# Perceiver block: cross-attention, self-attention and a routed expert layer

A Trainium2 kernel in raw Bass, and a series of changes to it. Each change is traced through the code, then its result is given.

The kernel runs its stages in turn: query projection, cross-attention over context chunks, a merge with self projection, self-attention, and a mixture of eight experts. Each stage writes one instruction stream per engine it uses and orders the streams with counting semaphores. In `self_attention`, `STEPS` is 8 (two batches times four head groups of four heads), and the sync engine loads stacked high and low parts of keys and queries into the slots of `kst` and `qst`. During step n, TensorE computes score tiles for step n + 1 (`peak`), whose row maxima VectorE reduces, while ScalarE exponentiates the 16 shifted score tiles of step n into `prob`. GpSimd adds pairs of `prob` tiles for the denominators, TensorE accumulates values in `ps_o`, and VectorE multiplies by the reciprocal before the result is stored.

## The inputs

The reference program's inputs, by name, type and shape:

~~~text
x: float32 [2, 512, 512]
ctx_1024: float32 [2, 8192, 512]
L0_xattn_Wq: float32 [512, 512]
L0_xattn_bq: float32 [512]
L0_xattn_Wk: float32 [512, 512]
L0_xattn_bk: float32 [512]
L0_xattn_Wv: float32 [512, 512]
L0_xattn_bv: float32 [512]
L0_xattn_Wo: float32 [512, 512]
L0_xattn_bo: float32 [512]
L0_attn_Wq: float32 [512, 512]
L0_attn_Wk: float32 [512, 512]
L0_attn_Wv: float32 [512, 512]
L0_attn_Wu: float32 [512, 512]
L0_attn_bu: float32 [512]
L0_ffn_router_w: float32 [512, 8]
L0_ffn_router_b: float32 [8]
L0_ffn_expert_w: float32 [8, 512, 512]
L0_ffn_expert_b: float32 [8, 512]
~~~

## The kernel

This version passes the check below. Parts that the changes do not touch are left out, as marked.

~~~python
from contextlib import ExitStack
import concourse.bass as bass
from concourse import mybir
F32 = mybir.dt.float32
F32R = mybir.dt.float32r
ALU = mybir.AluOpType
ACT = mybir.ActivationFunctionType
AX_X = mybir.AxisListType.X
P = 128
B = 2
T = 512
D = 512
DT = D // P
H = 16
HD = D // H
HG = P // HD
G = H // HG
KC = 512
KT = KC // P
TT = T // P
SCALE = float(HD) ** -0.5
EPS = 1e-5
STACK = 3 * HD
NT = B * TT
E = 8
ROWS = STACK + HG
BIG = 1e30
def fp(ap):
    return ap.bitcast(F32)
class Norm:
    def __init__(self, nc, ctx, tag, x, ident):
        sb = lambda name, shape, dt=F32: ctx.enter_context(nc.sbuf_tensor(f"{tag}_{name}", shape, dt))
        sem = lambda name: ctx.enter_context(nc.semaphore(f"{tag}_{name}"))
        self.x, self.ident = x, ident
        self.ps = ctx.enter_context(nc.psum_tensor(f"{tag}_ps_turn", [P, 2, 512], F32))
# ... lines 36 to 41 left out
    def vector_1_stats(self, dve, i):
        dve.bn_stats(self.stats[:, i, :], self.x[:, i, :]).then_inc(self.vector_steps, 1)
# ... lines 44 to 49 left out
    def scalar_3_root(self, act):
        act.wait_ge(self.vector_steps, 2 * NT + 1)
        act.activation(self.std[:], self.var[:], ACT.Sqrt).then_inc(self.std_done, 1)
# ... lines 53 to 78 left out
    def _tokens(self, k):
        return slice((k // DT) * T, (k // DT + 1) * T)
# ... lines 81 to 95 left out
def project_queries(nc, x, wq, bq, ident, q_split):
    with ExitStack() as ctx:
        sb = lambda name, shape, dt=F32: ctx.enter_context(nc.sbuf_tensor(name, shape, dt))
        sem = lambda name: ctx.enter_context(nc.semaphore(name))
        ps_q = ctx.enter_context(nc.psum_tensor("a_ps_q", [P, 2, 512], F32))
# ... lines 101 to 111 left out
        def _(sp):
            for b in range(B):
                sp.dma_start(xs[:, TT * b:TT * (b + 1), :], x[b].rearrange("(t p) d -> p t d", p=P)).then_inc(x_in[b], 16)
            sp.dma_start(w[:], wq).then_inc(w_in, 16)
            sp.dma_start(idn[:], ident).then_inc(c_in, 16)
            sp.dma_start(bias[:], bq).then_inc(c_in, 16)
            for m in range(B * G):
                sp.wait_ge(qh_done, m + 1)
                sp.dma_start(q_split[m // G, 0, m % G], fp(qh[:, m % 2, :])).then_inc(q_stored[m % 2], 16)
                sp.wait_ge(ql_done, m + 1)
                sp.dma_start(q_split[m // G, 1, m % G], fp(ql[:, m % 2, :])).then_inc(q_stored[m % 2], 16)
            for stored in q_stored:
                sp.wait_ge(stored, 16 * B * G)
        @block.scalar
        def _(act):
            act.wait_ge(w_in, 16)
            act.activation(wh[:], w[:], ACT.Copy).then_inc(wh_done, 1)
            norm.scalar_3_root(act)
            norm.scalar_6_hi(act)
            act.wait_ge(c_in, 32)
            for m in range(B * G):
                act.wait_ge(q_mm, m + 1)
                if m >= 2:
                    act.wait_ge(q_stored[m % 2], 32 * (m // 2))
                act.activation(qh[:, m % 2, :], ps_q[:, m % 2, :], ACT.Identity,
                               bias=bias[:, m % G:m % G + 1]).then_inc(qh_done, 1)
        @block.vector
        def _(dve):
            for i in range(NT):
                dve.wait_ge(x_in[i // TT], 16)
                norm.vector_1_stats(dve, i)
            norm.vector_2_variance(dve)
            dve.wait_ge(wh_done, 1)
            dve.tensor_tensor(wl[:], w[:], fp(wh[:]), ALU.subtract).then_inc(wl_done, 1)
            norm.vector_4_apply(dve)
            norm.vector_7_lo(dve)
            for m in range(B * G):
                dve.wait_ge(qh_done, m + 1)
                dve.scalar_tensor_tensor(ql[:, m % 2, :], ps_q[:, m % 2, :], bias[:, m % G:m % G + 1],
                                         fp(qh[:, m % 2, :]), ALU.add, ALU.subtract).then_inc(ql_done, 1)
        @block.tensor
        def _(pe):
            pe.wait_ge(c_in, 32)
            norm.tensor_5_turn(pe)
            pe.wait_ge(wl_done, 1)
            for m in range(B * G):
                b, g = m // G, m % G
                pe.wait_ge(norm.lo_done, DT * (b + 1))
                if m >= 2:
                    pe.wait_ge(ql_done, m - 1)
                exact_product(pe, ps_q[:, m % 2, :], lambda part, d: (wh, wl)[part][:, d, g * P:(g + 1) * P],
                              lambda part, d: (norm.hi, norm.lo)[part][:, d, b * T:(b + 1) * T]).then_inc(q_mm, 1)
def cross_attention(nc, ctx_t, wk, bk, wv, bv, ident, onehot, q_split, attended, CH):
    STEPS = CH * G
    NCH = B * CH
    with ExitStack() as ctx:
        sb = lambda name, shape, dt=F32: ctx.enter_context(nc.sbuf_tensor(name, shape, dt))
        sem = lambda name: ctx.enter_context(nc.semaphore(name))
        bank = lambda name, n=1: ctx.enter_context(nc.psum_tensor(name, [P, n, 512], F32))
# ... lines 171 to 212 left out
        def _(sp):
# ... lines 214 to 222 left out
            def stack_k(k, slot, par, free=None):
# ... lines 224 to 231 left out
                for j in range(HG):
                    rows = slice(HD * j, HD * (j + 1))
                    sp.dma_start(fp(kst[2 * HD:STACK, slot, j, :]), fp(knl[rows, par, :])).then_inc(kst_in[par], 16)
            stack_k(0, 0, 0)
            stack_k(1, 1, 1)
            stack_k(2, 2, 0)
            with sp.Fori(0, B) as b:
                for g in range(G):
                    for q, part in enumerate((0, 1, 0)):
                        src = q_split[bass.ds(b, 1), part, g].rearrange("o (j r) t -> r (o j) t", j=HG)
                        sp.dma_start(fp(qst[HD * q:HD * (q + 1), g]), src).then_inc(qst_in, 16)
                with sp.Fori(0, CH // 2) as c2:
                    for u in range(2):
                        for g in range(G):
                            C = b * CH + c2 * 2 + u
                            N = C * G + g
# ... lines 248 to 259 left out
        def _(act):
            act.wait_ge(c_in, 96)
            act.activation(wkh[:], prob[:, 0], ACT.Copy).then_inc(w_split, 1)
            act.activation(wvh[:], prob[:, 1], ACT.Copy).then_inc(w_split, 1)
            act.activation(idr[:], idn[:], ACT.Copy).then_inc(w_split, 1)
            for g in range(G):
                act.activation(kst[STACK:P, g], psum4[STACK:P], ACT.Copy).then_inc(w_split, 1)
            def split_hi(C, half):
                act.wait_ge(raw_in, 16 * C + 16)
                s = slice(2 * half, 2 * half + 2)
                act.activation(chi[:, s, :], raw[:, s, :], ACT.Copy).then_inc(ctx_hi, 1)
            def k_evac(k, proj, g, par, loaded=None):
                act.wait_ge(proj_mm, proj)
# ... lines 273 to 275 left out
            def v_evac(t, par, proj, pv=None):
# ... lines 277 to 279 left out
                act.copy(val[:, par, t, :], ps_p[:, 0, :]).then_inc(v_copied, 1)
            def shift_copy(M, g):
                act.wait_ge(shift_mm, M + 1)
                act.activation(qst[STACK:ROWS, g, 0], ps_x[STACK:ROWS, 0, :],
                               ACT.Copy).then_inc(shift_in, 1)
            def scale_exp(M):
                act.wait_ge(drop_made, M + 1)
                act.wait_ge(scale_made, M + 1)
                act.activation(scale_t[:], drop[:].rearrange("p (t j) -> p t j", t=TT).unsqueeze(3).to_broadcast(
                    [P, TT, HG, HD]), ACT.Exp, scale=SCALE).then_inc(scale_made, 1)
            def exps(N, b, t, heads):
                for j in heads:
# ... lines 292 to 294 left out
                    act.wait_ge(score_mm, 16 * N + 4 * t + j + 1)
                    act.activation(prob[:, t, j, :], ps_s[:, j % 2, :], ACT.Exp, scale=SCALE).then_inc(exp_done, 1)
            split_hi(0, 0)
            split_hi(0, 1)
# ... lines 299 to 302 left out
            with act.Fori(0, B) as b:
                shift_copy(b * (STEPS + 1), 0)
                scale_exp(b * (STEPS + 1))
                with act.Fori(0, CH // 2) as c2:
                    for u in range(2):
                        for g in range(G):
                            C = b * CH + c2 * 2 + u
                            N = C * G + g
                            exps(N, b, 0, range(4))
                            act.wait_ge(scale_mm, N + 1)
                            act.wait_ge(scaled, N + 1)
                            act.copy(scale_b[:], ps_x[:, 0, :]).then_inc(scale_in, 1)
                            k_evac(N + 3, n_proj(N) + 1, (g + 3) % G, (g + 1) % 2, n_stacked(C, g + 1))
                            if g == 0:
# ... lines 317 to 330 left out
        def _(dve):
            dve.memset(ones[:], 1.0).then_inc(ready, 1)
            dve.memset(val[:, 1, KT - 1], 0.0).then_inc(ready, 1)
            dve.memset(fp(nmax_w[:]), 0.0).then_inc(shift_in, 1)
            dve.memset(scale_t[:], 0.0).then_inc(scale_made, 1)
            dve.memset(nmax_new[:].bitcast(F32), BIG).then_inc(shift_in_2, 1)
            dve.memset(acc_o[:], 0.0).then_inc(o_added, 1)
            dve.memset(acc_d[:], 0.0).then_inc(d_added, 1)
            dve.memset(ps_o[:], 0.0).then_inc(pv_mm, 4)
            dve.memset(fp(nmax[:]), BIG).then_inc(nmax_kept, 1)
            dve.memset(scale_b[:], 0.0).then_inc(scaled, 1)
            dve.memset(tile_max[:], 0.0).then_inc(max_read, 16)
            dve.wait_ge(w_split, 2)
            dve.tensor_tensor(wkl[:], prob[:, 0], fp(wkh[:]), ALU.subtract).then_inc(w_split, 1)
            dve.tensor_tensor(wvl[:], prob[:, 1], fp(wvh[:]), ALU.subtract).then_inc(w_split, 1)
            dve.wait_ge(w_split, 9)
            dve.memset(prob[:], 0.0).then_inc(exp_done, 16)
            dve.memset(psum4[:], 0.0).then_inc(summed, 3)
            def split_lo(C, d):
                dve.wait_ge(ctx_hi, 2 * C + 1 + d // 2)
                dve.tensor_tensor(clo[:, d, :], raw[:, d, :], fp(chi[:, d, :]), ALU.subtract).then_inc(ctx_lo, 1)
            def k_evac(k, g, par):
                dve.wait_ge(k_hi, k + 1)
                dve.scalar_tensor_tensor(knl[:, par, :], ps_p[:, 0, :], bk_s[:, g:g + 1], fp(knh[:, par, :]),
                                         ALU.add, ALU.subtract).then_inc(k_lo, 1)
            def maxima(M, first, n):
                for k in range(first, first + n):
                    j, t = k // TT, k % TT
                    dve.wait_ge(max_mm, 16 * M + k + 1)
                    dve.tensor_reduce(tile_max[:, t, j:j + 1], ps_m[:, k % 2, :], AX_X, ALU.max,
                                      negate=True).then_inc(max_read, 1)
            def update_max(M, b, g):
# ... lines 363 to 366 left out
                dve.wait_ge(nmax_made, M + 1)
                dve.wait_ge(shift_in, M + 1)
                dve.tensor_copy(nmax_w[:, :, STACK:ROWS], fp(nmax_new[:]).rearrange("p (t j) -> p t j", t=TT)
                                ).then_inc(nmax_wide, 1)
                dve.wait_ge(scale_made, M + 1)
                dve.tensor_tensor(drop[:], fp(nmax_new[:]), fp(nmax[:, g, :]), ALU.subtract).then_inc(drop_made, 1)
                dve.wait_ge(drop_made, M + 1)
                dve.tensor_copy(nmax[:, g, :], fp(nmax_new[:])).then_inc(nmax_kept, 1)
            def shift_copy(M, g):
                dve.wait_ge(shift_in, M + 2)
                for j in range(1, HG):
                    dve.tensor_copy(qst[STACK:ROWS, g, j], fp(qst[STACK:ROWS, g, 0])).then_inc(shift_in_2, 1)
            def add_out(N, b, g):
                dve.wait_ge(pv_mm, n_pv(N, b, -1))
                dve.wait_ge(scaled, N + 1)
                dve.tensor_tensor(acc_o[:, g, :], ps_o[:, 0, :], acc_o[:, g, :], ALU.add).then_inc(o_added, 1)
            def add_den(N, b, g):
                dve.wait_ge(den_mm, N + b + 1)
                dve.tensor_tensor(acc_d[:, g, :], ps_d[:, 0, :], acc_d[:, g, :], ALU.add).then_inc(d_added, 1)
            for d in range(DT):
                split_lo(0, d)
# ... lines 388 to 390 left out
            with dve.Fori(0, B) as b:
                dve.wait_ge(nmax_kept, b * (STEPS + 2) + 1)
                dve.memset(fp(nmax[:]), BIG).then_inc(nmax_kept, 1)
                maxima(b * (STEPS + 1), 0, 16)
                update_max(b * (STEPS + 1), b, 0)
                shift_copy(b * (STEPS + 1), 0)
                with dve.Fori(0, CH // 2) as c2:
                    for u in range(2):
                        for g in range(G):
                            C = b * CH + c2 * 2 + u
                            N = C * G + g
                            M = N + b + 1
# ... lines 403 to 414 left out
                N = (b + 1) * STEPS
                add_out(N, b, G - 1)
                add_den(N, b, G - 1)
                dve.wait_ge(d_added, n_added(N, b))
                dve.reciprocal(acc_d[:], acc_d[:]).then_inc(inv_made, 1)
                dve.wait_ge(inv_made, b + 1)
                dve.tensor_tensor(acc_o[:], acc_o[:], acc_d[:], ALU.mult).then_inc(norm_mul, 1)
# ... lines 422 to 427 left out
        def _(pool):
            with pool.Fori(0, B) as b:
                with pool.Fori(0, STEPS // G) as c:
                    for g in range(G):
                        N = (b * CH + c) * G + g
                        if g == 0:
                            pool.wait_ge(nmax_kept, b * (STEPS + 2) + 2)
                        pool.wait_ge(scale_in, N + 1)
                        pool.wait_ge(d_added, n_added(N, b) - 1)
                        pool.tensor_tensor(acc_o[:, g, :], acc_o[:, g, :], scale_b[:], ALU.mult).then_inc(scaled_o, 1)
                        pool.tensor_tensor(acc_d[:, g, :], acc_d[:, g, :], scale_b[:], ALU.mult).then_inc(scaled, 1)
                        pool.wait_ge(exp_done, n_exp(N, 1, 3))
                        pool.wait_ge(den_mm, N + b + 1)
                        pool.tensor_tensor(psum4[:], prob[:, 0], prob[:, 1], ALU.add).then_inc(summed, 1)
                        for k in (1, 2):
                            pool.wait_ge(exp_done, n_exp(N, k + 1, 3))
                            pool.wait_ge(summed, n_summed(N, k))
                            pool.tensor_tensor(psum4[:], psum4[:], prob[:, k + 1], ALU.add).then_inc(summed, 1)
        @block.tensor
        def _(pe):
            pe.wait_ge(ready, 2)
            pe.wait_ge(w_split, 9)
            def project_k(part, g):
                wp, cp = ((wkh, chi), (wkh, clo), (wkl, chi))[part]
                for d in range(DT):
                    mm = pe.matmul(ps_p[:, 0, :], wp[:, d, g * P:(g + 1) * P], cp[:, d, :],
                                   start=(part == 0 and d == 0), stop=(part == 2 and d == DT - 1))
                if part == 2:
                    mm.then_inc(proj_mm, 1)
            def project_v(part, t):
                cp, wp = ((chi, wvh), (chi, wvl), (clo, wvh))[part]
                for d in range(DT):
# ... lines 460 to 463 left out
            def max_scores(M, g, k):
                j, t = k // TT, k % TT
                pe.wait_ge(max_read, n_max_read(M, k - 2))
                pe.matmul(ps_m[:, k % 2, :], qst[0:STACK, g, j, t * P:(t + 1) * P], kst[0:STACK, g, j, :],
                          start=True, stop=True).then_inc(max_mm, 1)
            def shift_rows(M):
                pe.wait_ge(nmax_wide, M + 1)
                for t in range(TT):
                    mm = pe.matmul(ps_x[:, 0, t * P:(t + 1) * P], nmax_w[:, t, :], idr[:], start=True, stop=True)
                mm.then_inc(shift_mm, 1)
            def scores(N, g, t, j):
                pe.wait_ge(exp_done, n_exp(N, t, j) - 2)
                pe.matmul(ps_s[:, j % 2, :], kst[0:ROWS, g, j, t * P:(t + 1) * P], qst[0:ROWS, g, j, :],
                          start=True, stop=True).then_inc(score_mm, 1)
            def values(N, par, g, t):
                pe.wait_ge(exp_done, n_exp(N, t, 3))
                for j in range(HG):
                    c = (g * HG + j) * HD
                    mm = pe.matmul(ps_o[j * HD:(j + 1) * HD, 0, :], val[:, par, t, c:c + HD], prob[:, t, j, :],
                                   start=(t == 0), stop=(t == KT - 1))
                mm.then_inc(pv_mm, 1)
            def denominators(N, b):
                pe.wait_ge(summed, n_summed(N - 1, 3))
                pe.wait_ge(d_added, n_added(N, b) - 1)
                for j in range(HG):
                    mm = pe.matmul(ps_d[j * HD:(j + 1) * HD, 0, :], ones[:], psum4[:, j, :], start=True, stop=True)
                mm.then_inc(den_mm, 1)
            def scale_rows(N, b):
                pe.wait_ge(scale_made, N + b + 2)
                pe.wait_ge(shift_in, N + b + 2)
                for t in range(TT):
                    mm = pe.transpose(ps_x[:, 0, t * P:(t + 1) * P], scale_t[:, t].rearrange("p j r -> p (j r)"), idn[:])
# ... lines 496 to 509 left out
            with pe.Fori(0, B) as b:
# ... lines 511 to 513 left out
                for k in range(16):
                    max_scores(M0, 0, k)
                pe.wait_ge(shift_in, M0 + 1)
                shift_rows(M0)
                pe.wait_ge(o_added, b * (STEPS + 1) + 1)
# ... lines 519 to 523 left out
                with pe.Fori(0, CH // 2) as c2:
                    for u in range(2):
                        for g in range(G):
                            C = b * CH + c2 * 2 + u
                            N = C * G + g
                            M = N + b + 1
# ... lines 530 to 535 left out
                            peak(1)
                            pe.wait_ge(shift_in, N + b + 2)
                            score(0, 0)
                            pe.wait_ge(shift_in_2, 3 * (N + b) + 2)
# ... lines 540 to 589 left out
                N = (b + 1) * STEPS
                values(N - 1, 1, G - 1, 3)
                denominators(N, b)
class Merge:
    def __init__(self, nc, ctx, tag):
        sb = lambda name, shape, dt=F32: ctx.enter_context(nc.sbuf_tensor(f"{tag}_{name}", shape, dt))
        sem = lambda name: ctx.enter_context(nc.semaphore(f"{tag}_{name}"))
        self.ps = ctx.enter_context(nc.psum_tensor(f"{tag}_ps_merge", [P, 2, 512], F32))
# ... lines 598 to 610 left out
    def scalar_2_hi(self, act):
        act.wait_ge(self.w_in, 16)
        act.activation(self.wh[:], self.w[:], ACT.Copy).then_inc(self.wh_done, 1)
        for b in range(B):
            act.wait_ge(self.o_in[b], 16)
            act.activation(self.oh[:, b], self.o[:, b], ACT.Copy).then_inc(self.oh_done, 1)
    def gpsimd_2_bias(self, pool):
        pool.wait_ge(self.bias_in, 16)
# ... lines 619 to 622 left out
    def vector_3_lo(self, dve):
        dve.wait_ge(self.wh_done, 1)
        dve.tensor_tensor(self.wl[:], self.w[:], fp(self.wh[:]), ALU.subtract).then_inc(self.wl_done, 1)
        for b in range(B):
            dve.wait_ge(self.oh_done, b + 1)
            dve.tensor_tensor(self.ol[:, b], self.o[:, b], fp(self.oh[:, b]), ALU.subtract).then_inc(self.ol_done, 1)
    def tensor_4_product(self, pe):
        pe.wait_ge(self.wl_done, 1)
        for i in range(NT):
# ... lines 632 to 635 left out
            exact_product(pe, self.ps[:, i % 2, :], lambda part, d: (self.oh, self.ol)[part][:, b, d, t * P:(t + 1) * P],
                          lambda part, d: (self.wh, self.wl)[part][:, d, :]).then_inc(self.mm, 1)
    def vector_5_add(self, dve, i):
        dve.wait_ge(self.mm, i + 1)
# ... lines 640 to 642 left out
def project_self(nc, x, attended, wo, bo, w_qkv, cos, sin, ident, x1, qk_split, v_out):
    with ExitStack() as ctx:
        sb = lambda name, shape, dt=F32: ctx.enter_context(nc.sbuf_tensor(name, shape, dt))
        sem = lambda name: ctx.enter_context(nc.semaphore(name))
        idn = sb("c_id", [P, P])
        merge = Merge(nc, ctx, "cm")
        ps_e = ctx.enter_context(nc.psum_tensor("c_ps_pair", [P, 2, 2, 512], F32))
# ... lines 650 to 664 left out
        PAIRS = 2 * B * 2
        @block.sync
        def _(sp):
# ... lines 668 to 680 left out
            for m in range(PAIRS):
                which, b, e = m // (2 * B), (m // 2) % B, m % 2
                for r in range(2):
                    rows = slice(r * HD // 2, (r + 1) * HD // 2)
                    for part, src, done in ((0, part_h, ph_done), (1, part_l, pl_done)):
                        sp.wait_ge(done, 2 * m + r + 1)
                        dst = qk_split[b, which, part, 2 * e:2 * e + 2, :, rows].rearrange("g j r t -> (g j) r t")
                        sp.dma_start(dst, fp(src[:, m % 2, r, :])).then_inc(parts_out[m % 2], 16)
            for i in range(NT):
                sp.wait_ge(v_done, i + 1)
# ... lines 691 to 697 left out
        def _(pool):
            merge.gpsimd_2_bias(pool)
            for m in range(PAIRS):
                pool.wait_ge(mults, 4 * m + 2)
                if m:
                    pool.wait_ge(pl_done, 2 * m - 1)
                pool.tensor_tensor(turned_qk[:, 0], prod[:, 0], prod[:, 1], ALU.subtract).then_inc(turns, 1)
                pool.wait_ge(mults, 4 * m + 4)
                if m:
                    pool.wait_ge(pl_done, 2 * m)
                pool.tensor_tensor(turned_qk[:, 1], prod[:, 2], prod[:, 3], ALU.add).then_inc(turns, 1)
        @block.scalar
        def _(act):
            merge.scalar_2_hi(act)
            def weights(n):
                act.wait_ge(w_in, 16 * (n + 1))
                if n == 1:
                    act.wait_ge(merge.mm, NT)
                if n == 2:
                    act.wait_ge(pair_mm, PAIRS // 2)
                act.activation(parts[n][0][:], merge.w[:], ACT.Copy).then_inc(wh_done, 1)
            weights(0)
            norm.scalar_3_root(act)
            norm.scalar_6_hi(act)
            weights(1)
            for m in range(PAIRS):
                for r in range(2):
                    act.wait_ge(turns, 2 * m + r + 1)
                    if m >= 2:
                        act.wait_ge(parts_out[m % 2], 64 * (m // 2))
                    act.activation(part_h[:, m % 2, r, :], turned_qk[:, r], ACT.Copy).then_inc(ph_done, 1)
                if m == PAIRS // 2:
                    weights(2)
            for i in range(NT):
                act.wait_ge(v_mm, i + 1)
                if i >= 2:
                    act.wait_ge(v_sent[i % 2], 16 * (i // 2))
                act.copy(val[:, i % 2, :], ps_e[:, 0, i % 2, :]).then_inc(v_done, 1)
        @block.vector
        def _(dve):
            merge.vector_3_lo(dve)
            for i in range(NT):
                merge.vector_5_add(dve, i)
                norm.vector_1_stats(dve, i)
            norm.vector_2_variance(dve)
            def weights(n):
                dve.wait_ge(wh_done, n + 1)
                high, low = parts[n]
                dve.tensor_tensor(low[:], merge.w[:], fp(high[:]), ALU.subtract).then_inc(wl_done, 1)
            weights(0)
            norm.vector_4_apply(dve)
            norm.vector_7_lo(dve)
            weights(1)
            dve.wait_ge(c_in, 48)
            for m in range(PAIRS):
                e = m % 2
                dve.wait_ge(pair_mm, m + 1)
                if m:
                    dve.wait_ge(turns, 2 * m)
                for n, (half, tab) in enumerate(((0, 0), (1, 1), (0, 1), (1, 0))):
                    dve.tensor_tensor(prod[:, n], ps_e[:, m % 2, half, :], table[:, tab, e, :], ALU.mult).then_inc(mults, 1)
                for r in range(2):
                    dve.wait_ge(ph_done, 2 * m + r + 1)
                    dve.tensor_tensor(part_l[:, m % 2, r, :], turned_qk[:, r], fp(part_h[:, m % 2, r, :]),
                                      ALU.subtract).then_inc(pl_done, 1)
                if m == PAIRS // 2:
                    weights(2)
        @block.tensor
        def _(pe):
            pe.wait_ge(c_in, 48)
            merge.tensor_4_product(pe)
            norm.tensor_5_turn(pe)
            for m in range(PAIRS):
                b, e = (m // 2) % B, m % 2
                pe.wait_ge(wl_done, 1 + m // (2 * B))
                pe.wait_ge(norm.lo_done, DT * (b + 1))
                if m >= 2:
                    pe.wait_ge(mults, 4 * (m - 1))
                for half in range(2):
                    c = (2 * half + e) * P
                    mm = exact_product(pe, ps_e[:, m % 2, half, :], lambda part, d: parts[m // (2 * B)][part][:, d, c:c + P],
                                       lambda part, d: (norm.hi, norm.lo)[part][:, d, b * T:(b + 1) * T])
                mm.then_inc(pair_mm, 1)
            pe.wait_ge(wl_done, 3)
            for i in range(NT):
                if i < 2:
                    pe.wait_ge(mults, 4 * (PAIRS - 1))
                else:
                    pe.wait_ge(v_done, i - 1)
                exact_product(pe, ps_e[:, 0, i % 2, :], lambda part, d: (norm.hi, norm.lo)[part][:, d, i * P:(i + 1) * P],
                              lambda part, d: parts[2][part][:, d, :]).then_inc(v_mm, 1)
def self_attention(nc, qk_split, v_in, ident, onehot, attended):
    STEPS = B * G
    SLOTS = 3
    with ExitStack() as ctx:
        sb = lambda name, shape, dt=F32: ctx.enter_context(nc.sbuf_tensor(name, shape, dt))
        sem = lambda name: ctx.enter_context(nc.semaphore(name))
        bank = lambda name, n=1: ctx.enter_context(nc.psum_tensor(name, [P, n, 512], F32))
        ps_s, ps_m, ps_o, ps_d, ps_x = (bank("d_ps_score", 2), bank("d_ps_max", 2), bank("d_ps_out", 2),
                                        bank("d_ps_den"), bank("d_ps_turn"))
        idn, idr, ones = sb("d_idn", [P, P]), sb("d_idr", [P, P], F32R), sb("d_ones", [P, HD])
        hot = sb("d_hot", [P, HG, T])
        kst, qst = sb("d_kst", [P, SLOTS, HG, T], F32R), sb("d_qst", [P, SLOTS, HG, T], F32R)
        val = sb("d_val", [P, B, TT, D])
        prob, pair = sb("d_prob", [P, TT, HG, T]), sb("d_pair", [P, 2, HG, T])
        tile_max, nmax_w = sb("d_tile_max", [P, TT, HG]), sb("d_nmax_w", [P, TT, P], F32R)
        inv, out = sb("d_inv", [P, T]), sb("d_out", [P, 2, T])
        c_in, v_in_sem, zeroed, consts = sem("d_c_in"), sem("d_v_in"), sem("d_zeroed"), sem("d_consts")
        stack_in = [sem("d_stack_in0"), sem("d_stack_in1")]
        max_mm, max_read, wide = sem("d_max_mm"), sem("d_max_read"), sem("d_wide")
        shift_mm, shift_in = sem("d_shift_mm"), sem("d_shift_in")
        score_mm, exp_done, pv_mm, summed, den_mm = (sem("d_score_mm"), sem("d_exp_done"), sem("d_pv_mm"),
                                                     sem("d_summed"), sem("d_den_mm"))
        inv_done, out_done, out_sent = sem("d_inv_done"), sem("d_out_done"), [sem("d_out_sent0"), sem("d_out_sent1")]
        block = ctx.enter_context(nc.Block())
        @block.sync
        def _(sp):
            sp.dma_start(idn[:], ident).then_inc(c_in, 16)
            sp.dma_start(hot[STACK:P], onehot).then_inc(c_in, 16)
            def stacks(n):
                b, g = n // G, n % G
                for which, dst, order in ((1, kst, (0, 0, 1)), (0, qst, (0, 1, 0))):
                    for q, part in enumerate(order):
                        sp.dma_start(fp(dst[HD * q:HD * (q + 1), n % SLOTS]), qk_split[b, which, part, g].rearrange(
                            "j r t -> r j t")).then_inc(stack_in[n % 2], 16)
            stacks(0)
            for b in range(B):
                sp.dma_start(val[:, b], v_in[b]).then_inc(v_in_sem, 16)
            stacks(1)
            sp.wait_ge(max_mm, 1)
            stacks(2)
            for n in range(STEPS):
                if n + 3 < STEPS:
                    sp.wait_ge(score_mm, 16 * (n + 1))
                    stacks(n + 3)
                sp.wait_ge(out_done, n + 1)
                sp.dma_start(attended[n // G, :, n % G, :], out[:, n % 2, :]).then_inc(out_sent[n % 2], 16)
            for sent in out_sent:
                sp.wait_ge(sent, 8 * STEPS)
        @block.gpsimd
        def _(pool):
            for n in range(STEPS):
                for k in range(2):
                    pool.wait_ge(exp_done, 16 * n + 8 * k + 8)
                    if n:
                        pool.wait_ge(den_mm, n)
                    pool.tensor_tensor(pair[:, k], prob[:, 2 * k], prob[:, 2 * k + 1], ALU.add).then_inc(summed, 1)
        @block.scalar
        def _(act):
            act.wait_ge(c_in, 32)
            act.activation(idr[:], idn[:], ACT.Copy).then_inc(consts, 1)
            for s in range(SLOTS):
                act.activation(kst[STACK:P, s], hot[STACK:P], ACT.Copy).then_inc(consts, 1)
            def shift_copy(n, j):
                act.wait_ge(shift_mm, n + 1)
                act.activation(qst[STACK:ROWS, n % SLOTS, j], ps_x[STACK:ROWS, 0, :], ACT.Copy).then_inc(shift_in, 1)
            for j in range(HG):
                shift_copy(0, j)
            for n in range(STEPS):
                for t in range(TT):
                    for j in range(HG):
                        if n and j == 0:
                            act.wait_ge(pv_mm, 4 * (n - 1) + t + 1)
                            act.wait_ge(summed, 2 * (n - 1) + t // 2 + 1)
                        act.wait_ge(score_mm, 16 * n + 4 * t + j + 1)
                        act.activation(prob[:, t, j, :], ps_s[:, j % 2, :], ACT.Exp, scale=SCALE).then_inc(exp_done, 1)
                        if t == 3 and n + 1 < STEPS:
                            for head in ((), (0,), (1,), (2, 3))[j]:
                                shift_copy(n + 1, head)
        @block.vector
        def _(dve):
            dve.memset(ones[:], 1.0).then_inc(zeroed, 1)
            dve.memset(fp(nmax_w[:]), 0.0).then_inc(zeroed, 1)
            def maxima(n, first, count):
                for k in range(first, first + count):
                    dve.wait_ge(max_mm, 16 * n + k + 1)
                    dve.tensor_reduce(tile_max[:, k % TT, k // TT:k // TT + 1], ps_m[:, k % 2, :], AX_X, ALU.max,
                                      negate=True).then_inc(max_read, 1)
            def shift(n):
                dve.wait_ge(max_read, 16 * n + 16)
                if n:
                    dve.wait_ge(shift_mm, n)
                else:
                    dve.wait_ge(zeroed, 2)
                dve.tensor_copy(nmax_w[:, :, STACK:ROWS], tile_max[:]).then_inc(wide, 1)
            def inverse(n, q):
                dve.wait_ge(den_mm, n + 1)
                if n:
                    dve.wait_ge(out_done, n)
                tokens = slice(q * P, (q + 1) * P)
                dve.reciprocal(inv[:, tokens], ps_d[:, 0, tokens]).then_inc(inv_done, 1)
            def finish(n):
                dve.wait_ge(inv_done, TT * (n + 1))
                if n >= 2:
                    dve.wait_ge(out_sent[n % 2], 16 * (n // 2))
                dve.wait_ge(pv_mm, 4 * n + 4)
                dve.tensor_tensor(out[:, n % 2, :], ps_o[:, n % 2, :], inv[:], ALU.mult).then_inc(out_done, 1)
            maxima(0, 0, 16)
            shift(0)
            for n in range(STEPS):
                last = n + 1 == STEPS
                if not last:
                    maxima(n + 1, 0, 9)
                if n:
                    for q in range(TT):
                        inverse(n - 1, q)
                        if not last:
                            maxima(n + 1, 9 + q, 1)
                    finish(n - 1)
                elif not last:
                    maxima(n + 1, 9, 4)
                if not last:
                    maxima(n + 1, 13, 3)
                    shift(n + 1)
            for q in range(TT):
                inverse(STEPS - 1, q)
            finish(STEPS - 1)
        @block.tensor
        def _(pe):
            pe.wait_ge(zeroed, 2)
            pe.wait_ge(consts, 1 + SLOTS)
            def max_scores(n, k):
                s, j, t = n % SLOTS, k // TT, k % TT
                if 16 * n + k >= 2:
                    pe.wait_ge(max_read, 16 * n + k - 1)
                pe.matmul(ps_m[:, k % 2, :], qst[0:STACK, s, j, t * P:(t + 1) * P], kst[0:STACK, s, j, :],
                          start=True, stop=True).then_inc(max_mm, 1)
            def shift_rows(n):
                pe.wait_ge(wide, n + 1)
                for t in range(TT):
                    mm = pe.matmul(ps_x[:, 0, t * P:(t + 1) * P], nmax_w[:, t, :], idr[:], start=True, stop=True)
                mm.then_inc(shift_mm, 1)
            def values(n, t):
                pe.wait_ge(exp_done, 16 * n + 4 * t + 4)
                for j in range(HG):
                    c = ((n % G) * HG + j) * HD
                    mm = pe.matmul(ps_o[j * HD:(j + 1) * HD, n % 2, :], val[:, n // G, t, c:c + HD], prob[:, t, j, :],
                                   start=(t == 0), stop=(t == TT - 1))
                mm.then_inc(pv_mm, 1)
            def denominators(n):
                pe.wait_ge(summed, 2 * n + 2)
                if n:
                    pe.wait_ge(inv_done, TT * n)
                for k in range(2):
                    for j in range(HG):
                        mm = pe.matmul(ps_d[j * HD:(j + 1) * HD, 0, :], ones[:], pair[:, k, j, :], start=(k == 0), stop=(k == 1))
                mm.then_inc(den_mm, 1)
            def scores(n, t, j):
                if 16 * n + 4 * t + j >= 2:
                    pe.wait_ge(exp_done, 16 * n + 4 * t + j - 1)
                pe.matmul(ps_s[:, j % 2, :], kst[0:ROWS, n % SLOTS, j, t * P:(t + 1) * P], qst[0:ROWS, n % SLOTS, j, :],
                          start=True, stop=True).then_inc(score_mm, 1)
            pe.wait_ge(stack_in[0], 96)
            for k in range(16):
                max_scores(0, k)
            shift_rows(0)
            pe.wait_ge(v_in_sem, 16 * B)
            for n in range(STEPS):
                last = n + 1 == STEPS
                peak = lambda k: None if last else max_scores(n + 1, k)
                if not last:
                    pe.wait_ge(stack_in[(n + 1) % 2], 96 * ((n + 1) // 2 + 1))
                peak(0)
                peak(1)
                peak(2)
                for j in range(HG):
                    pe.wait_ge(shift_in, HG * n + j + 1)
                    scores(n, 0, j)
                    if n and j == 0:
                        values(n - 1, 3)
                    peak(3 + j)
                scores(n, 1, 0)
                peak(7)
                scores(n, 1, 1)
                if n:
                    denominators(n - 1)
                peak(8)
                scores(n, 1, 2)
                peak(9)
                scores(n, 1, 3)
                if n >= 2:
                    pe.wait_ge(out_done, n - 1)
                values(n, 0)
                peak(10)
                scores(n, 2, 0)
                scores(n, 2, 1)
                peak(11)
                values(n, 1)
                peak(12)
                scores(n, 2, 2)
                peak(13)
                scores(n, 2, 3)
                peak(14)
                scores(n, 3, 0)
                peak(15)
                values(n, 2)
                scores(n, 3, 1)
                if not last:
                    shift_rows(n + 1)
                scores(n, 3, 2)
                scores(n, 3, 3)
            values(STEPS - 1, 3)
            denominators(STEPS - 1)
def experts(nc, x1, attended, wu, bu, ident, router_w, router_b, index, expert_w, expert_b, out):
    with ExitStack() as ctx:
        sb = lambda name, shape, dt=F32: ctx.enter_context(nc.sbuf_tensor(name, shape, dt))
        sem = lambda name: ctx.enter_context(nc.semaphore(name))
        idn = sb("e_id", [P, P])
        ps_y = ctx.enter_context(nc.psum_tensor("e_ps_y", [P, 2, 512], F32))
        ps_r = ctx.enter_context(nc.psum_tensor("e_ps_router", [P, 512], F32))
        ps_c = ctx.enter_context(nc.psum_tensor("e_ps_coef", [P, 512], F32))
# ... lines 1009 to 1025 left out
        def _(sp):
            sp.dma_start(idn[:], ident).then_inc(c_in, 16)
            sp.dma_start(rw[:], router_w).then_inc(c_in, 16)
            sp.dma_start(rb[:], router_b.partition_broadcast(P)).then_inc(c_in, 16)
            sp.dma_start(idx8[:], index.partition_broadcast(P)).then_inc(c_in, 16)
            sp.dma_start(eb[:], expert_b).then_inc(c_in, 16)
            merge.sync_1_load(sp, x1, attended, wu, bu)
            sp.dma_start(raw[:], expert_w[0]).then_inc(raw_in, 16)
            with sp.Fori(1, E) as e:
                sp.wait_ge(wl_done, e)
                sp.dma_start(raw[:], expert_w[bass.ds(e, 1)].rearrange("o p d n -> (o p) d n")).then_inc(raw_in, 16)
            for b in range(B):
                sp.wait_ge(y_read, NT * (E - 1) + TT * (b + 1))
                sp.dma_start(out[b].rearrange("(t p) d -> p t d", p=P), merge.y[:, TT * b:TT * (b + 1), :]).then_inc(sent, 16)
            sp.wait_ge(sent, 16 * B)
        @block.gpsimd
        def _(pool):
            merge.gpsimd_2_bias(pool)
        @block.scalar
        def _(act):
            act.wait_ge(c_in, 80)
            act.activation(rwh[:], rw[:], ACT.Copy).then_inc(rwh_done, 1)
            merge.scalar_2_hi(act)
            norm.scalar_3_root(act)
            norm.scalar_6_hi(act)
            def weights(e, slot, free=None):
                act.wait_ge(raw_in, 16 * e + 16)
                if free is not None:
                    act.wait_ge(y_mm, free)
                act.activation(wh[:, slot], raw[:], ACT.Copy).then_inc(wh_done, 1)
            weights(0, 0)
            act.wait_ge(chain, 3)
            act.activation(ex[:], pick[:], ACT.Exp).then_inc(ex_done, 1)
            act.wait_ge(coef_mm, 1)
            act.copy(coef_t[:, 0:T], ps_c[0:E, :]).then_inc(coef_in, 1)
            act.wait_ge(coef_mm, 2)
            act.copy(coef_t[:, T:2 * T], ps_c[0:E, :]).then_inc(coef_in, 1)
            weights(1, 1)
            with act.Fori(0, E // 2 - 1) as h:
                for slot in range(2):
                    weights(2 * h + 2 + slot, slot, NT * (2 * h + 1 + slot))
        @block.vector
        def _(dve):
            dve.wait_ge(rwh_done, 1)
            dve.tensor_tensor(rwl[:], rw[:], fp(rwh[:]), ALU.subtract).then_inc(rwl_done, 1)
            merge.vector_3_lo(dve)
            for i in range(NT):
# ... lines 1073 to 1077 left out
            def weights(e, slot):
                dve.wait_ge(wh_done, e + 1)
                dve.tensor_tensor(wl[:, slot], raw[:], fp(wh[:, slot]), ALU.subtract).then_inc(wl_done, 1)
            steps = [0]
            def link(ins):
# ... lines 1083 to 1123 left out
        def _(pe):
# ... lines 1125 to 1145 left out
            def apply(e, slot, first=False):
                pe.wait_ge(wl_done, e + 1)
                for i in range(NT):
# ... lines 1149 to 1152 left out
                    exact_product(pe, ps_y[:, i % 2, :], lambda part, d: (norm.hi, norm.lo)[part][:, d, i * P:(i + 1) * P],
                                  lambda part, d: (wh, wl)[part][:, slot, d, :]).then_inc(y_mm, 1)
            apply(0, 0, True)
            apply(1, 1)
# ... lines 1157 to 1159 left out
def perceiver_block(nc, a, out):
    scratch = lambda name, shape: nc.dram_tensor(name, shape, F32, kind="Internal").ap()
# ... lines 1162 to 1172 left out
def kernel(**inputs):
# ... lines 1174 to 1190 left out
    arrays = {
# ... lines 1192 to 1200 left out
        "router_w": tiles(x["L0_ffn_router_w"]), "router_b": np.ascontiguousarray(np.tile(x["L0_ffn_router_b"], NT)).reshape(1, NT, E),
# ... lines 1202 to 1208 left out
    for name, a in arrays.items():
        feed[f"in_{name}"] = np.ascontiguousarray(a)
        ins[name] = nc.dram_tensor(f"in_{name}", a.shape, F32, kind="ExternalInput").ap()
    out = nc.dram_tensor("out", (B, T, D), F32, kind="ExternalOutput").ap()
# ... lines 1213 to 1216 left out
~~~

## The check

Each version is built for the chip and then run in the instruction-level simulator with its race detector on. The run must end, and the outputs must be finite and agree with the reference within bounds. A version can fail by a data race (a PSUM bank conflict among them), a semaphore race, a deadlock, NaN or inf, wrong values, a read of memory that it has not written, or a refusal by the build. The simulator fills memory that was never written with NaN and refuses most reads of bytes that still belong to an earlier tile.

## Change 1, to the kernel above

~~~diff
--- before.py
+++ after.py
@@ -978,15 +978,17 @@
                 if n >= 2:
                     pe.wait_ge(out_done, n - 1)
                 values(n, 0)
-                peak(10)
-                scores(n, 2, 0)
-                scores(n, 2, 1)
-                peak(11)
-                values(n, 1)
-                peak(12)
-                scores(n, 2, 2)
-                peak(13)
-                scores(n, 2, 3)
+                peak(8)
+                scores(n, 1, 2)
+                if n:
+                    denominators(n - 1)
+                peak(9)
+                scores(n, 1, 3)
+                for j in range(HG):
+                    scores(n, 2, j)
+                    peak(10 + j)
+                    if j == 1:
+                        values(n, 1)
                 peak(14)
                 scores(n, 3, 0)
                 peak(15)
~~~

In `self_attention`'s tensor program, the change rewrites the run of `peak`, `scores` and `values` calls after `values(n, 0)` into a block with `denominators(n - 1)` and a loop over heads. Two things are to be checked: whether each step issues every `peak` and `scores` tile exactly once, matching the `max_mm` and `score_mm` counts, and whether `den_mm` rises once per step, as `inverse` expects.

The unchanged lines above `values(n, 0)` already issue `peak(8)`, `scores(n, 1, 2)`, `peak(9)` and `scores(n, 1, 3)`, and the new block issues all four again. `score_mm` rises by 18 a step instead of 16, and so does `max_mm` in steps 0 to 6.

In step 0, `maxima(1, 0, 9)` has VectorE read tile 8 from `ps_m[:, 0, :]` once `max_mm` reaches 25, which the first `peak(8)` supplies. The second `peak(8)` is `max_scores(1, 8)`: it writes the same bank on all 128 partitions after `max_read` 23. PE's strongest earlier wait, in the first `peak(9)`, was for 24, the read of tile 7. The read of tile 8 makes count 25, which no PE wait ahead of the second `peak(8)` asks for. Write and read of one bank are unordered, a collision by the Trainium skill's PSUM page.

`denominators(n - 1)` also stands twice, so from step 1 `den_mm` rises by two where `inverse` expects one. That fault and the repeated `scores` are met later, because the repeated `peak(8)` of step 0 precedes both in PE's program.

Verdict: it fails with a data race.

Result: the version failed with a data race.

~~~text
PsumBankConflict: PSUM bank conflict (core 0): PE WRITE(d_ps_max) and the earlier DVE READ(d_ps_max) both use PSUM bank 2, partitions 0-31, and nothing orders them: the earlier instruction is DVE instruction #3717 and engine PE is only synchronized with DVE instructions through #3716. Two engines may not access one 2048-byte PSUM bank within the same 32-partition quadrant at the same time, reads included and whether or not their bytes overlap (here partitions 0-127 on DVE and 0-127 on PE): the bank is one single-ported RAM per partition and the hardware does not arbitrate. On trn2 the NEFF runs to completion and NRT reports TRAINIUM_NC_ERROR_TYPE_PSUM_COLLISION (NRT_EXEC_COMPLETED_WITH_ERR, code 1004), a colliding read can return corrupted data and a colliding Activation or DVE write is mostly dropped; measured for every pairing of a PE write, an Activation read or write and a DVE read or write in one block, clean across quadrants and across banks. Order the two with a semaphore wait, or put them on different banks. (neuron-cc's scheduler fences such pairs, in a pass concourse does not run; Tile serializes the accesses to each PSUM bank.)
[cut]
~~~

## Change 2, to the kernel above

~~~diff
--- before.py
+++ after.py
@@ -848,22 +848,21 @@
             act.activation(idr[:], idn[:], ACT.Copy).then_inc(consts, 1)
             for s in range(SLOTS):
                 act.activation(kst[STACK:P, s], hot[STACK:P], ACT.Copy).then_inc(consts, 1)
-            def shift_copy(n, j):
+            def shift_copy(n):
                 act.wait_ge(shift_mm, n + 1)
-                act.activation(qst[STACK:ROWS, n % SLOTS, j], ps_x[STACK:ROWS, 0, :], ACT.Copy).then_inc(shift_in, 1)
-            for j in range(HG):
-                shift_copy(0, j)
+                for j in range(HG):
+                    act.activation(qst[STACK:ROWS, n % SLOTS, j], ps_x[STACK:ROWS, 0, :], ACT.Copy).then_inc(shift_in, 1)
+            shift_copy(0)
             for n in range(STEPS):
                 for t in range(TT):
                     for j in range(HG):
+                        if t == 3 and j == 2 and n + 1 < STEPS:
+                            shift_copy(n + 1)
                         if n and j == 0:
                             act.wait_ge(pv_mm, 4 * (n - 1) + t + 1)
                             act.wait_ge(summed, 2 * (n - 1) + t // 2 + 1)
                         act.wait_ge(score_mm, 16 * n + 4 * t + j + 1)
                         act.activation(prob[:, t, j, :], ps_s[:, j % 2, :], ACT.Exp, scale=SCALE).then_inc(exp_done, 1)
-                        if t == 3 and n + 1 < STEPS:
-                            for head in ((), (0,), (1,), (2, 3))[j]:
-                                shift_copy(n + 1, head)
         @block.vector
         def _(dve):
             dve.memset(ones[:], 1.0).then_inc(zeroed, 1)
@@ -959,34 +958,32 @@
                     pe.wait_ge(stack_in[(n + 1) % 2], 96 * ((n + 1) // 2 + 1))
                 peak(0)
                 peak(1)
+                if n:
+                    values(n - 1, 3)
                 peak(2)
                 for j in range(HG):
                     pe.wait_ge(shift_in, HG * n + j + 1)
                     scores(n, 0, j)
-                    if n and j == 0:
-                        values(n - 1, 3)
-                    peak(3 + j)
+                    if j < 3:
+                        peak(3 + j)
                 scores(n, 1, 0)
+                peak(6)
+                scores(n, 1, 1)
                 peak(7)
-                scores(n, 1, 1)
-                if n:
-                    denominators(n - 1)
-                peak(8)
-                scores(n, 1, 2)
-                peak(9)
-                scores(n, 1, 3)
                 if n >= 2:
                     pe.wait_ge(out_done, n - 1)
                 values(n, 0)
-                peak(10)
-                scores(n, 2, 0)
-                scores(n, 2, 1)
-                peak(11)
-                values(n, 1)
-                peak(12)
-                scores(n, 2, 2)
-                peak(13)
-                scores(n, 2, 3)
+                peak(8)
+                scores(n, 1, 2)
+                if n:
+                    denominators(n - 1)
+                peak(9)
+                scores(n, 1, 3)
+                for j in range(HG):
+                    scores(n, 2, j)
+                    peak(10 + j)
+                    if j == 1:
+                        values(n, 1)
                 peak(14)
                 scores(n, 3, 0)
                 peak(15)
~~~

The change makes `shift_copy` copy all heads at once, before the `Exp` of `t == 3, j == 2`, and reorders `peak`, `values` and `denominators` on the tensor engine. Two things are to be checked: whether `shift_rows(n + 1)` can finish without any `Exp` queued behind `shift_copy(n + 1)`, and whether `values(n - 1, 3)` and `values(n, 0)` find their `exp_done` and `out_done` counts reachable from their new places.

`shift_rows(n + 1)` waits for `wide` at n + 2, raised by `shift(n + 1)` after 16 tile reads. `peak(0)` to `peak(15)` stand once each, all ahead of it. VectorE's interleaved `inverse(n - 1, q)` and `finish(n - 1)` need `den_mm` n and `pv_mm` 4n, from `denominators(n - 1)` and `values(n - 1, 3)`, also ahead, and ahead of `peak(11)`, the first tile that waits for a read behind `inverse`. The largest Exp count PE asks for before that point is 16n + 12, in `values(n, 2)` and `scores(n, 3, 1)`. ScalarE has 16n + 14 Exps in front of `shift_copy(n + 1)`, so none behind it is needed.

`values(n - 1, 3)` asks for `exp_done` 16n. `shift_rows(n)` and all 16 `scores` of step n - 1 precede it, so those Exps can finish. `values(n, 0)` asks for 16n + 4, and the four `scores(n, 0, j)` precede it; their Exps wait on `pv_mm` 4(n - 1) + 1 and `summed` 2(n - 1) + 1, both products of step n - 1. `out_done` n - 1 comes from `finish(n - 2)`, which VectorE places before `shift(n)`, and `shift_in` already made step n's scores depend on `shift(n)`. Both counts are reachable.

Verdict: it passes the check.

Result: the version passed the check.

## Change 3, on top of change 2

~~~diff
--- before.py
+++ after.py
@@ -824,7 +824,6 @@
             for b in range(B):
                 sp.dma_start(val[:, b], v_in[b]).then_inc(v_in_sem, 16)
             stacks(1)
-            sp.wait_ge(max_mm, 1)
             stacks(2)
             for n in range(STEPS):
                 if n + 3 < STEPS:
~~~

The change removes the sync engine's wait on `max_mm` between `stacks(1)` and `stacks(2)`, so the three loads are issued one after another. Two things are to be checked: whether `stack_in[0]` reaching 96 proves that all six transfers of `stacks(0)` have landed, and whether nothing else touches the rows of slot 2 in `kst` and `qst` that `stacks(2)` writes while it is in flight.

`stack_in` holds two semaphores chosen by `n % 2`, so `stacks(0)` and `stacks(2)` both raise `stack_in[0]`. Each call issues three transfers into `kst` and three into `qst`, 16 counts apiece, 96 in all. With the wait gone, only the `val` loads and `stacks(1)` are issued between the two calls, and nothing waits for completion. All twelve transfers can be in flight on one semaphore.

PE's first wait for a stack is `pe.wait_ge(stack_in[0], 96)`. By the Trainium skill's DMA page, each participating DMA engine posts its own increment and completion is not FIFO per issuing engine. Early counts from `stacks(2)` can therefore fill in for missing counts of `stacks(0)`, and `max_scores(0, 0)` may then read rows of slot 0 that have not arrived.

In slot 2, the transfers write rows 0 to 95, while ScalarE writes only rows from `STACK`, 96, up. The first reader, `max_scores(2, k)`, runs in step 1 behind `stack_in[0]` at 192, the sum of both calls, and `stacks(4)` waits for `score_mm` 32. That place holds; the count of 96 does not prove that `stacks(0)` has landed, a semaphore race.

Verdict: it fails with a semaphore race.

Result: the version failed with a semaphore race.

~~~text
SemaphoreRace: PE (I-7033) waits for semaphore $194 d_stack_in0 >= 96, which can be met by SP (I-6142) (incremented it to 16), SP (I-6143) (incremented it to 32), SP (I-6144) (incremented it to 48), SP (I-6145) (incremented it to 64), SP (I-6146) (incremented it to 80), SP (I-6147) (incremented it to 96) and also by SP (I-6156) (incremented it to 112), SP (I-6157) (incremented it to 128), SP (I-6158) (incremented it to 144), SP (I-6159) (incremented it to 160), SP (I-6160) (incremented it to 176), SP (I-6161) (incremented it to 192): on hardware the wait may pass after either.
~~~
